# A change to a kernel

A Trainium2 kernel in raw Bass. Each change is traced through the code before it is run; then its result is given, and at the end why.

## The inputs

From the reference program:

~~~python
kernel_name = 'mk_flamingo_gated_d4_seqx_r8_8ba167'
~~~

The reference program's inputs, by name, type and shape:

~~~text
x: float32 [8, 100, 128]
ctx_1024: float32 [8, 1444, 128]
mask_1x1xSxS2_ik0: int32 [1, 1, 100, 1444]
mask_BxS2_bf1: bool [8, 1444]
g_xattn: float32 [4]
g_ffn: float32 [4]
L0_xattn_Wq: float32 [128, 128]
L0_xattn_bq: float32 [128]
L0_xattn_Wk: float32 [128, 128]
L0_xattn_bk: float32 [128]
L0_xattn_Wv: float32 [128, 128]
L0_xattn_bv: float32 [128]
L0_xattn_Wo: float32 [128, 128]
L0_xattn_bo: float32 [128]
L0_ffn_w_router: float32 [128]
L0_ffn_W1: float32 [128, 512]
L0_ffn_b1: float32 [512]
L0_ffn_W2: float32 [512, 128]
L0_ffn_b2: float32 [128]
L1_xattn_Wqkv: float32 [128, 384]
L1_xattn_bqkv: float32 [384]
L1_xattn_Wqkv_aux: float32 [128, 384]
L1_xattn_bqkv_aux: float32 [384]
L1_xattn_Wo: float32 [128, 128]
L1_xattn_bo: float32 [128]
L1_xattn_g: float32 [16]
L1_ffn_slot_init: float32 [64, 128]
L1_ffn_slot_scale: float32 [64, 1]
L1_ffn_w1: float32 [64, 256]
L1_ffn_b1: float32 [64]
L1_ffn_w2: float32 [64, 64]
L1_ffn_b2: float32 [64]
L1_ffn_gru_wih: float32 [384, 128]
L1_ffn_gru_whh: float32 [384, 128]
L1_ffn_gru_bih: float32 [384]
L1_ffn_gru_bhh: float32 [384]
L1_ffn_wv: float32 [128, 128]
L1_ffn_bv: float32 [128]
L1_ffn_wo: float32 [128, 128]
L1_ffn_bo: float32 [128]
L1_ffn_tau: float32 [1]
L2_xattn_ln_x_g: float32 [128]
L2_xattn_ln_x_b: float32 [128]
L2_xattn_ln_l_g: float32 [128]
L2_xattn_ln_l_b: float32 [128]
L2_xattn_qn_g: float32 [64]
L2_xattn_kn_g: float32 [64]
L2_xattn_Wq: float32 [128, 1024]
L2_xattn_Wkv: float32 [128, 2048]
L2_xattn_Wout: float32 [1024, 128]
L2_xattn_bout: float32 [128]
L2_ffn_W_fc: float32 [512, 128]
L2_ffn_ln_w: float32 [512]
L2_ffn_ln_b: float32 [512]
L2_ffn_W_proj: float32 [128, 512]
L3_xattn_Wq: float32 [128, 128]
L3_xattn_bq: float32 [128]
L3_xattn_Wk: float32 [128, 128]
L3_xattn_bk: float32 [128]
L3_xattn_Wv: float32 [128, 128]
L3_xattn_bv: float32 [128]
L3_ffn_uzman_embeddings: float32 [8, 128]
L3_ffn_W1: float32 [8, 128, 512]
L3_ffn_b1: float32 [8, 512]
L3_ffn_W2: float32 [8, 512, 128]
L3_ffn_b2: float32 [8, 128]
L3_ffn_onbellek_durumu: float32 [8]
~~~

## The kernel

This version passes the check below. Parts that the changes do not touch are left out, as marked.

~~~python
from contextlib import ExitStack
import concourse.bass as bass
from concourse import mybir
F32 = mybir.dt.float32
BF16 = mybir.dt.bfloat16
I32 = mybir.dt.int32
U8 = mybir.dt.uint8
ALU = mybir.AluOpType
ACT = mybir.ActivationFunctionType
AX = mybir.AxisListType
B, T, D = 8, 100, 128
H = 16
S2 = 1444
NCH = 12
CK = 121
LAST = S2 - (NCH - 1) * CK
# ... lines 17 to 24 left out
BANK = 512
LN_EPS = 1e-5
OFF = -1e30
GROUP = 4 * T
ROWS = [CK] * (NCH - 1) + [LAST]
FIRST_WEIGHTS = ("q0", "k0", "v0", "o0", "bq0", "bk0", "bv0", "bo0")
PAIR_OF_ONES = 1.0 + 0x3F80 / 2 ** 23
def flamingo(nc, A, out):
    ctx = ExitStack()
    with ctx:
        def sb(name, shape, dt=F32):
            return ctx.enter_context(nc.sbuf_tensor(name, shape, dt))
        sems = {}
        def sem(name):
            if name not in sems:
                sems[name] = ctx.enter_context(nc.semaphore(name))
            return sems[name]
# ... lines 42 to 49 left out
        ident = sb("ident", [128, 128])
        identb = sb("identb", [128, 128], BF16)
        low_rows = sb("low_rows", [32, 1])
        before = sb("before", [T, T])
        ones = sb("ones", [128, 128])
# ... lines 55 to 60 left out
        head_gates = sb("head_gates", [128, 2, H])
        ctxT = sb("ctxT", [D, (NCH + 1) * D])
        ctxk = sb("ctxk", [128, NCH + 1, D])
        M = sb("M", [128, 4 * GROUP])
        arena = sb("arena", [128, 13 * 1600])
        psum = ctx.enter_context(nc.psum_tensor("psum", [128, 8, BANK], F32))
# ... lines 67 to 84 left out
        Vo_w, o = carve(o, [128, NCH * H * 9])
        own_Vo_w, o = carve(o, [128, H * 9])
        P3, o = carve(o, [128, 3, 2 * GROUP])
        summed, o = carve(o, [128, GROUP])
        own_summed, o = carve(o, [128, GROUP])
        shares, o = carve(o, [T, 2, H])
# ... lines 91 to 99 left out
        Vo = Vo_w.rearrange("p (c h d) -> p c h d", c=NCH, h=H)
        own_Vo = own_Vo_w.rearrange("p (h d) -> p h d", h=H)
# ... lines 102 to 114 left out
        mB = sb("mB", [128, 4 * GROUP])
        xkT = sb("xkT", [D, S2 + T])
        qeff = sb("qeff", [D, H, T])
        Psum = sb("Psum", [128, 4 * GROUP])
        own_M = mB[0:T, :]
        kf = Psum[:, 0:S2]
        kr = qeff[:, :, :].rearrange("p h q -> p (h q)")[:, 0:S2]
        qf = Psum[:, 0:BT]
# ... lines 123 to 125 left out
        maski = Psum[:, 0:NCH * T]
# ... lines 127 to 139 left out
        qe3, o = carve(o, [D, BT + T])
        qkv3, o = carve(o, [T, B, 3 * D])
        q3c, o = carve(o, [D, T])
        P1, o = carve(o, [T, S2])
        PT3, o = carve(o, [128, NCH, T])
        AT3, o = carve(o, [D, T])
        y3, o = carve(o, [T, D])
        st3, o = carve(o, [T, 64])
        assert o <= w3a_off(), o
        S_all, _ = carve(0, [128, 13, 4 * GROUP])
        sq = Psum[:, 0:1024]
        stage = ctxT[:, :].rearrange("p (c d) -> p c d", c=NCH + 1)
        scratch = qeff[:, :, :].rearrange("p h q -> p (h q)")[:, 0:NCH * D].rearrange("p (c d) -> p c d", c=NCH)
        qn = xn[:, :, :].rearrange("p b d -> p (b d)")
        qnt = xnT[:, :].rearrange("p (t q) -> p t q", t=8)
        values2 = wideA[:, :, :].rearrange("p b d -> p (b d)")
# ... lines 156 to 161 stand in the diff
        kbias = sb("kbias", [128, B, NCH])
        kbc = sb("kbc", [128, NCH + 1])
        kmask = sb("kmask", [128, B, NCH], U8)
        block = ctx.enter_context(nc.Block())
        def bank(i, parts, cols):
            return psum[0:parts, i, 0:cols]
        def slot(s, parts, cols):
            return psum[0:parts, 2 * s:2 * s + 2, 0:cols]
        def bc(v, shape, at):
            return v.unsqueeze(at).broadcast_to(shape)
        def ternary_hidden(bb):
            if bb < 4:
                return hid[0:T, :, :].rearrange("p a b -> p (a b)")[:, bb * 512:(bb + 1) * 512]
            return (g0, g1, g2, g3)[bb - 4][0:T, :]
        class Ring:
            def __init__(self, name, size, plan):
# ... lines 178 to 197 left out
        class Uses:
            def __init__(self, name, uses, tail):
                self.uses, self.at = uses, {u[0:2]: n for n, u in enumerate(uses)}
# ... lines 201 to 206 left out
            def slot_of(self, *use):
                return self.uses[self.at[use]][2]
            def before_fill(self, pe, b, *use):
                n = self.at[use]
                same = [m for m, u in enumerate(self.uses) if u[2] == self.uses[n][2]]
                earlier = [m for m in same if m < n]
                m, lap = (earlier[-1], b) if earlier else (same[-1], b - 1)
                pe.wait_ge(self.emptied[self.uses[m][3]], self.emptied_count(lap, *self.uses[m][0:2]))
            def full_count(self, b, *use):
                return (b + 1) * self.nfull + self.at[use] + 1
            def emptied_count(self, b, *use):
                n = self.at[use]
                e = self.uses[n][3]
                return (b + 1) * self.per[e] + sum(u[3] == e for u in self.uses[:n + 1])
        def layer2_uses():
            order = [("norm", 0, "act")]
            for c in range(NCH + 1):
                if c < NCH:
                    order.append(("norm", c + 1, "act"))
                order += [("score", 2 * c, "dve"), ("score", 2 * c + 1, "act")]
            order += [("turn", 0, "dve"), ("turn", 1, "dve"), ("row", 0, "dve"), ("shift", 0, "act"), ("shift", 1, "act")]
            tail = [("context", 0, "act"), ("context", 1, "act"), ("query", 0, "dve"), ("turned", 0, "act"),
# ... lines 229 to 236 stand in the diff
        TURN, QUERY = 8, 10
        def attention_order(layer):
            units = [("max", 0, u, "dve") for u in range(2 * NCH)]
            head = []
            if layer == 1:
                head = [("max", 1, 0, "dve"), ("max", 1, 1, "dve")]
                units[16:16] = [("exp", 1, 0, "act"), ("exp", 1, 1, "act")]
                units[8:8] = [("turn", 1, 0, "dve"), ("turn", 1, 1, "dve"), ("row", 1, 0, "dve")]
            return (head + units
                    + [("turn", 0, 0, "dve"), ("turn", 0, 1, "dve"), ("keys", 0, 0, "act"), ("keys", 0, 1, "act"),
                       ("row", 0, 0, "dve"), ("values", 0, 0, "dve"), ("values", 0, 1, "dve")]
                    + [("exp", 0, u, "act") for u in range(2 * NCH)])
        FINISH = [(1, 5, 9), (1, 4, 7, 10)]
        OWN_WEIGHED, OWN_TAKEN = 19, 22
        ORDER = [attention_order(0), attention_order(1)]
# ... lines 252 to 256 left out
        def _(sp):
            sp.dma_start(x[:, :, :], A["x"].rearrange("b t d -> t b d")).then_inc(sem("first_loaded"), 16)
            for tile, name in ((ident, "c_ident"), (identb, "c_identb"), (low_rows, "c_low_rows"),
# ... lines 260 to 267 left out
            sp.dma_start(maski.bitcast(I32).rearrange("p (c q) -> p c q", c=NCH)[0:CK, 0:NCH - 1, :],
                         A["mask0"][0:(NCH - 1) * CK, :].rearrange("(c p) q -> p c q", p=CK)
                         ).then_inc(sem("first_loaded"), 16)
            sp.dma_start(maski.bitcast(I32).rearrange("p (c q) -> p c q", c=NCH)[0:LAST, NCH - 1, :],
                         A["mask0"][(NCH - 1) * CK:S2, :]).then_inc(sem("first_loaded"), 16)
# ... lines 273 to 277 left out
            with nc.allow_non_contiguous_dma(reason="a small mask, keys onto partitions"):
                for bb in range(B):
                    sp.dma_start(kmask[0:CK, bb, 0:NCH - 1],
                                 A["mask2"][bb, 0:(NCH - 1) * CK].rearrange("(c p) -> p c", p=CK)
                                 ).then_inc(sem("later_loaded"), 16)
                    sp.dma_start(kmask[0:LAST, bb, NCH - 1:NCH],
                                 A["mask2"][bb, (NCH - 1) * CK:S2].rearrange("(c p) -> p c", c=1)
                                 ).then_inc(sem("later_loaded"), 16)
            def load_keys(b, ctxk=ctxk):
                sp.dma_start(ctxk[0:CK, 0:NCH - 1, :],
                             A["ctx"][b, 0:(NCH - 1) * CK, :].rearrange("(c p) d -> p c d", p=CK)
                             ).then_inc(sem("ctx_keys_loaded"), 16)
                sp.dma_start(ctxk[0:LAST, NCH - 1, :], A["ctx"][b, (NCH - 1) * CK:S2, :]
                             ).then_inc(sem("ctx_keys_loaded"), 16)
            def stack_keys(layer, b, half):
                k0, k1 = (0, 6 * CK) if half == 0 else (6 * CK, S2)
                for r, part in enumerate(KEY_PART):
                    sp.dma_start(keys_st[16 * r:16 * r + 16, :, k0:k1], kparts[:, part, k0:k1]
                                 ).then_inc(sem(f"a{layer}_keys_stacked_{half}"), 16)
            def stack_queries(first, signal):
                for par in range(2):
                    for r, part in enumerate(QUERY_PART):
                        sp.dma_start(q1[16 * r + 8 * par:16 * r + 8 * par + 8, :, par * T:(par + 1) * T],
                                     qparts[64 * par:64 * par + 64, part, :][:, bass.ds(first, T)]
                                     ).then_inc(sem(signal), 16)
            def stack_own_keys(first, signal):
                for r, part in enumerate(KEY_PART):
                    sp.dma_start(own_keys_st[16 * r:16 * r + 16, :, :], own_kparts[:, part, :][:, bass.ds(first, T)]
# ... lines 306 to 383 left out
        def _(pe):
            def mm(o, l, r, start=True, stop=True, **k):
                return pe.matmul(o, l, r, start=start, stop=stop, skip_group_check=True, **k)
            def turn_xn(n):
                pe.wait_ge(sem("xn_ready"), n + 1)
                n = n if n < 4 else n - 1
                for half in range(2):
                    for i in range(4):
                        m = pe.transpose(bank(half, D, BANK)[:, i * T:(i + 1) * T], xn[:, 4 * half + i, :],
                                         ident[0:T, 0:T])
# ... lines 394 to 399 left out
            def attention(layer):
# ... lines 401 to 409 left out
                for c in range(NCH):
# ... lines 411 to 413 left out
                    m = mm(bank(bk, ROWS[c], BANK)[:, (c % 4) * D:(c % 4 + 1) * D],
                           ctxT[:, c * CK:c * CK + ROWS[c]], wv[:, :])
# ... lines 416 to 418 left out
                def finish(b, k):
# ... lines 420 to 422 left out
                    if k < layer + 1:
                        for j in range(4):
                            m = pe.transpose(bank(7, T, BANK)[:, j * 128:(j + 1) * 128],
                                             (summed, own_summed)[k][:, j * T:(j + 1) * T], ident[:, :])
                    elif k == layer + 1:
                        m = pe.transpose(bank(7, D, T), heads[:, :], ident[0:T, 0:T])
                    else:
                        mm(bank(7, T, D), headsT[:, :], wo[:, :], stop=False)
                        m = mm(bank(7, T, D), ones[0:1, 0:T], bo[0:1, :], start=False)
                    m.then_inc(sem(p + "heads_by_pe"), 1)
                with pe.Fori(0, B) as b:
                    def scores(n, g, u, q):
                        s = n % 3
                        c, hh = u // 2, u % 2
                        r = ROWS[c] if g == 0 else T
                        kst = keys_st if g == 0 else own_keys_st
                        masked = layer == 0
                        if masked:
                            for i in range(2):
                                mm(bank(2 * s + i, r, GROUP), identb[0:r, 0:r],
                                   bc(maskb[0:r, c, :], [r, 4, T], 1), stop=False)
                        for t in range(4):
                            m = mm(bank(2 * s + t // 2, r, GROUP)[:, (t % 2) * 2 * T:(t % 2 + 1) * 2 * T],
                                   kst[0:STACK, 4 * hh + t, c * CK:c * CK + r], q[0:STACK, 4 * hh + t, :],
                                   start=not masked)
                        m.then_inc(ring.full, 1)
                    def weigh(g, w, done):
                        c, hh = w // 2, w % 2
                        r = ROWS[c] if g == 0 else T
# ... lines 452 to 459 left out
                        for par in range(2):
                            for t in range(4):
# ... lines 462 to 464 left out
                                m = mm(psum[32 * t:32 * t + 9, 6 + g, col:col + T],
# ... lines 466 to 470 left out
                    for n, (kind, g, u, _) in enumerate(ORDER[layer]):
# ... lines 472 to 487 left out
                        elif kind == "turn":
                            r = CK if g == 0 else T
                            src = M if g == 0 else own_M
# ... lines 491 to 493 left out
                            for k in range(8):
                                h = 8 * u + k
                                m = pe.transpose(bank(2 * s + k // 4, T, BANK)[:, (k % 4) * CK:(k % 4) * CK + r],
                                                 src[0:r, h * T:(h + 1) * T], ident[0:r, 0:r])
                            m.then_inc(ring.full, 1)
                        elif kind == "row":
                            pe.wait_ge(sem(p + f"max_ready_{g}"), b + 1)
                            pe.transpose(bank(2 * s, 32, T), mx[:, g, :], ident[0:T, 0:T]).then_inc(ring.full, 1)
# ... lines 502 to 508 left out
                        elif kind == "values":
                            for k, c in enumerate(range(8) if u == 0 else range(8, NCH)):
                                m = mm(bank(2 * s + k // 4, ROWS[c], BANK)[:, (k % 4) * D:(k % 4 + 1) * D],
                                       ctxT[:, c * CK:c * CK + ROWS[c]], wv[:, :])
# ... lines 513 to 542 left out
            for bb in range(B):
# ... lines 544 to 546 left out
                m = mm(o, ones[0:1, 0:T], W["f0b2"][0:1, :], start=False)
# ... lines 548 to 559 left out
            mm(bank(2, D, 1), g0[0:NSLOT, 0:D], ones[0:NSLOT, 0:1])
            pe.transpose(bank(3, D, NSLOT), g0[0:NSLOT, 0:D], ident[0:NSLOT, 0:NSLOT]).then_inc(sem("slots_by_pe"), 1)
# ... lines 562 to 580 left out
            mm(bank(1, D, BANK), ones[0:T, :], big1[0:T, 0:B * NSLOT]).then_inc(sem("slots_by_pe"), 1)
            for bb in range(B):
                m = pe.transpose(bank(4 + bb // 4, NSLOT, BANK)[:, (bb % 4) * T:(bb % 4 + 1) * T],
                                 big1[0:T, bb * NSLOT:(bb + 1) * NSLOT], ident[0:T, 0:T])
            m.then_inc(sem("slots_by_pe"), 1)
            pe.wait_ge(sem("slots_by_dve"), STEP["gi_ready"])
            for g, bk in enumerate((2, 3, 6)):
                m = mm(bank(bk, D, BANK), W["f1wih"][:, g * D:(g + 1) * D], g3[:, :])
            m.then_inc(sem("slots_by_pe"), 1)
            pe.wait_ge(sem("slots_by_dve"), STEP["slots_new"])
            mm(bank(0, D, BANK), W["f1wv"][:, :], g2[:, :]).then_inc(sem("slots_by_pe"), 1)
            pe.wait_ge(sem("slots_by_act"), STEP["slot_values"])
            for bb in range(B):
                m = mm(bank(2 + bb // 4, NSLOT, BANK)[:, (bb % 4) * D:(bb % 4 + 1) * D],
                       g3[:, bb * NSLOT:(bb + 1) * NSLOT], W["f1wo"][:, :])
            m.then_inc(sem("slots_by_pe"), 1)
            pe.wait_ge(sem("slots_by_act"), STEP["slot_outputs"])
            for bb in range(B):
                o = bank(6 + bb // 4, T, BANK)[:, (bb % 4) * D:(bb % 4 + 1) * D]
                mm(o, hid[0:NSLOT, 1, bb * T:(bb + 1) * T], big2[0:NSLOT, bb * D:(bb + 1) * D], stop=False)
                m = mm(o, ones[0:1, 0:T], W["f1bo"][0:1, :], start=False)
# ... lines 602 to 607 stand in the diff
                ring.before_fill(pe, b, *use)
                return ring.slot_of(*use)
            def filled(m):
                m.then_inc(ring.full, 1)
            def turn_context(b):
                pe.wait_ge(sem("a2_keys_normalised"), b + 2)
                for half, chunks in enumerate((range(0, 8), range(8, 13))):
                    s = fill(b, "context", half)
                    for k, c in enumerate(chunks):
                        m = pe.transpose(bank(2 * s + k // 4, D, BANK)[:, (k % 4) * CK:(k % 4) * CK + rows[c]],
                                         stage[0:rows[c], c, :], ident[0:rows[c], 0:rows[c]])
                    filled(m)
            def project_queries(b):
                pe.wait_ge(ring.emptied["act"], ring.emptied_count(b, "context", 1))
                s = fill(b, "query", 0)
                for i in range(2):
                    m = mm(bank(2 * s + i, T, BANK), xkT[:, S2:S2 + T], W["q2"][:, i * BANK:(i + 1) * BANK])
                filled(m)
            def carry_queries(b):
                pe.wait_ge(sem("a2_q_normalised"), b + 2)
                s = fill(b, "turned", 0)
                for t in range(8):
                    m = pe.transpose(bank(2 * s + t // 4, D, BANK)[:, (t % 4) * T:(t % 4 + 1) * T],
                                     qn[:, t * D:(t + 1) * D], ident[0:T, 0:T])
# ... lines 632 to 641 left out
            def finish2(b, k):
                if k == 0:
                    pe.wait_ge(sem("a2_contexts_copied_by_dve"), b + 1)
                    pe.wait_ge(sem("a2_contexts_copied_by_act"), b + 1)
                    for h in range(H):
                        m = mm(bank(6 + h // 8, T, BANK)[:, (h % 8) * DH:(h % 8 + 1) * DH],
                               mB[:, h * T:(h + 1) * T], W["kv2"][:, H * DH + h * DH:H * DH + (h + 1) * DH])
                elif k == 1:
                    pe.wait_ge(sem("a2_heads_by_dve"), 2 * b + 1)
                    for t in range(8):
                        m = pe.transpose(bank(6 + t // 4, D, BANK)[:, (t % 4) * T:(t % 4 + 1) * T],
                                         values2[:, t * D:(t + 1) * D], ident[0:T, 0:T])
                else:
# ... lines 655 to 657 left out
                    m = mm(bank(6, T, D), ones[0:1, 0:T], W["bo2"][0:1, :], start=False)
# ... lines 659 to 666 left out
            with pe.Fori(0, B) as b:
                def norms(c):
# ... lines 669 to 671 left out
                    for i in range(2):
                        m = mm(bank(2 * s + i, rows[c], BANK), columns2(c), W["kv2"][:, i * BANK:(i + 1) * BANK])
# ... lines 674 to 676 left out
                for c in range(13):
                    if c < NCH:
                        norms(c + 1)
                    for half in range(2):
# ... lines 681 to 683 left out
                        for i in range(2):
                            j = 2 * half + i
                            m = mm(bank(2 * s + i, rows[c], GROUP), columns2(c), qeff[:, 4 * j:4 * j + 4, :])
# ... lines 687 to 689 left out
                for half in range(2):
                    pe.wait_ge(sem("a2_column_max"), 2 * b + half + 1)
                    s = fill(b, "turn", half)
                    for k in range(8):
                        h = 8 * half + k
                        m = pe.transpose(bank(2 * s + k // 4, T, BANK)[:, (k % 4) * CK:(k % 4 + 1) * CK],
                                         M[0:CK, h * T:(h + 1) * T], ident[0:CK, 0:CK])
# ... lines 697 to 699 left out
                filled(pe.transpose(bank(2 * s, 16, T), stat[0:T, 0, 0:16], ident[0:T, 0:T]))
                for half in range(2):
                    pe.wait_ge(sem("a2_shift_ready"), 2 * b + half + 1)
                    s = fill(b, "shift", half)
                    for i in range(2):
                        j = 2 * half + i
                        m = mm(bank(2 * s + i, 128, GROUP), ones[0:16, :], M[0:16, j * GROUP:(j + 1) * GROUP])
                    filled(m)
                last = [u for u in ring.uses[0:ring.nhead] if u[2] == 2][-1]
                for c in range(13):
                    r = rows[c]
                    pe.wait_ge(sem("a2_probs_ready"), b * 13 + c + 1)
                    if c == 0:
                        pe.wait_ge(ring.emptied[last[3]], ring.emptied_count(b, *last[0:2]))
                        pe.wait_ge(sem("a2_heads_by_dve"), 2 * b + 2)
                        pe.wait_ge(sem("a2_stage_copied"), b + 1)
# ... lines 716 to 721 stand in the diff
                        turn_context(b)
# ... lines 723 to 735 stand in the diff
            pe.wait_ge(sem("stages_by_dve"), STEP["ternary_sums"])
            mm(bank(2, 128, 2), ones[:, :], small[:, 16:18]).then_inc(sem("ternary_scale"), 1)
            turn_xn(5)
            pe.wait_ge(sem("stages_by_dve"), STEP["ternary_ready"])
            for bb in range(B):
                if bb >= 2:
                    pe.wait_ge(sem("f2_gelu"), bb - 1)
                mm(bank(2 + bb % 2, T, BANK), xnT[:, bb * T:(bb + 1) * T], W["f2fc"][:, :]
                   ).then_inc(sem("f2_hidden_psum"), 1)
            for bb in range(B):
                pe.wait_ge(sem("f2_normalised"), bb + 1)
                if bb >= 2:
                    pe.wait_ge(sem("f2_turned"), bb - 1)
                for f in range(4):
                    m = pe.transpose(bank(4 + bb % 2, 128, BANK)[:, f * T:(f + 1) * T],
                                     big1[0:T, (bb % 2) * 512 + f * 128:(bb % 2) * 512 + (f + 1) * 128],
                                     ident[0:T, 0:T])
# ... lines 753 to 778 left out
            with pe.Fori(0, B) as b:
                pe.wait_ge(sem("a3_exp"), b + 1)
                pe.wait_ge(sem("a3_turned_copied"), b + 1)
                for c in range(NCH):
                    m = pe.transpose(bank(4 + c // 4, ROWS[c], BANK)[:, (c % 4) * T:(c % 4 + 1) * T],
                                     P1[:, c * CK:c * CK + ROWS[c]], ident[0:T, 0:T])
# ... lines 785 to 789 left out
                for c in range(NCH):
                    m = mm(bank(7, D, T), ctxk[0:ROWS[c], c, :], PT3[0:ROWS[c], c, :], start=c == 0, stop=c == NCH - 1)
# ... lines 792 to 796 left out
            pe.transpose(bank(2, D, E3), g0[0:E3, 0:D], ident[0:E3, 0:E3]).then_inc(sem("experts_by_pe"), 1)
# ... lines 798 to 812 left out
            for bb in range(B):
                m = pe.transpose(bank(bb // 4, E3, BANK)[:, (bb % 4) * T:(bb % 4 + 1) * T],
                                 g2[0:T, bb * E3:(bb + 1) * E3], ident[0:T, 0:T])
# ... lines 816 to 835 left out
        def _(act):
# ... lines 837 to 848 left out
            def turned(n):
                root_of_rows()
                n = n if n < 4 else n - 1
                for half in range(2):
                    act.wait_ge(sem("xnT_in_psum"), 2 * n + half + 1)
                    act.copy(xnT[:, half * HALF:(half + 1) * HALF], bank(half, D, HALF)
# ... lines 855 to 857 left out
            def attention(layer):
# ... lines 859 to 867 left out
                def second_part(count):
                    act.wait_ge(sem(p + "keys_rest"), count)
                    act.copy(kparts[:, 1, :], kr).then_inc(sem(p + "key_parts_2"), 1)
# ... lines 871 to 883 left out
                with act.Fori(0, B) as b:
                    act.wait_ge(sem(p + "queries_stacked"), 16 * 12 * (b + 1))
                    for dst in (q2, own_q2)[0:layer + 1]:
                        i = act.copy(dst[0:SHIFT, :, :], q1[0:SHIFT, :, :])
# ... lines 888 to 890 left out
                    act.copy(Vo[:, :, :, 0:8], Vn.rearrange("p c (h d) -> p c h d", h=H)
                             ).then_inc(sem(p + "values_placed"), 1)
                    done = 0
                    for n, (kind, g, u, _) in enumerate(ORDER[layer]):
# ... lines 895 to 897 left out
                        if kind == "exp":
                            r = ROWS[u // 2] if g == 0 else T
# ... lines 900 to 902 left out
                            act.activation(P3[0:r, done % 3, :].rearrange("p (a k) -> p a k", a=2),
                                           slot(n % 3, r, GROUP), ACT.Exp).then_inc(ring.emptied["act"], 1)
# ... lines 905 to 939 left out
            act.copy(hid[0:NSLOT, 1, :].rearrange("p (a k) -> p a k", a=2), slot(2, NSLOT, HALF)
# ... lines 941 to 952 left out
            act.copy(big2[0:NSLOT, :].rearrange("p (a k) -> p a k", a=2), slot(1, NSLOT, BANK)
# ... lines 954 to 959 left out
            act.sem_inc(sem("a2_contexts_copied_by_act"), 1)
# ... lines 961 to 963 left out
            def take_norms(b, r, c, at):
                act.wait_ge(sem("a2_squares_summed"), event(b, c))
                act.activation(n2[0:r, at, :], n2[0:r, at, :], ACT.Sqrt).then_inc(sem("a2_norms"), 1)
            def copy_context(b):
                act.wait_ge(ring.full, ring.full_count(b, "context", 0))
                act.copy(xkT[:, 0:8 * CK].rearrange(pair, a=2), slot(ring.slot_of("context", 0), D, 4 * CK)
# ... lines 970 to 972 left out
                act.copy(xkT[:, S2:S2 + T], bank(2 * s + 1, D, T))
                act.copy(xkT[:, 8 * CK:S2], bank(2 * s, D, S2 - 8 * CK)).then_inc(ring.emptied["act"], 1)
# ... lines 975 to 978 left out
            def carry(b):
# ... lines 980 to 983 left out
                for half in range(2):
                    act.wait_ge(ring.full, ring.full_count(b, "carried", half))
                    act.copy(qeff[:, 8 * half:8 * half + 8, :].rearrange("p (t a) q -> p a t q", a=2),
                             slot(ring.slot_of("carried", half), D, GROUP).rearrange("p a (t q) -> p a t q", t=4)
                             ).then_inc(ring.emptied["act"], 1)
            def place_context():
                act.copy(ctxk[:, :, :], stage).then_inc(sem("a2_stage_copied"), 1)
            def copy_values(b):
                act.wait_ge(sem("a2_heads_by_pe"), 3 * b + 2)
                act.copy(xnT[:, :].rearrange(pair, a=2), slot(3, D, HALF)).then_inc(sem("a2_heads_by_act"), 1)
# ... lines 994 to 997 left out
            with act.Fori(0, B) as b:
                rows = ROWS + [T]
                def square_keys(c):
                    act.wait_ge(ring.full, ring.full_count(b, "norm", c))
                    act.activation(sq[0:rows[c], :].rearrange(pair, a=2), slot(ring.slot_of("norm", c), rows[c], BANK),
                                   ACT.Square).then_inc(ring.emptied["act"], 1)
                square_keys(0)
                take_norms(b, rows[0], 0, 0)
                for c in range(13):
                    r = rows[c]
# ... lines 1008 to 1010 left out
                    for half, heads_of in ((0, range(ACT_HEADS)), (1, range(8))):
                        act.wait_ge(ring.full, ring.full_count(b, "score", 2 * c + half))
                        s = ring.slot_of("score", 2 * c + half)
                        for k in heads_of:
                            h = 8 * half + k
                            i = act.activation(S_all[0:r, c, h * T:(h + 1) * T],
                                               bank(2 * s + k // 4, r, GROUP)[:, (k % 4) * T:(k % 4 + 1) * T],
                                               ACT.Copy, scale=rk[0:r, c % 2, h:h + 1])
                        i.then_inc(sem("a2_scaled_by_act") if half == 0 else ring.emptied["act"], 1)
                    if c < NCH:
                        take_norms(b, rows[c + 1], c + 1, (c + 1) % 2)
                    if c == VALUES_TURNED + 1:
                        copy_values(b)
                act.activation(warm[:, :], ones[0:1, 0:1], ACT.Exp)
                for half in range(2):
                    act.wait_ge(ring.full, ring.full_count(b, "shift", half))
                    act.copy(mB[:, 2 * half * GROUP:(2 * half + 2) * GROUP].rearrange(pair, a=2),
                             slot(ring.slot_of("shift", half), 128, GROUP)).then_inc(ring.emptied["act"], 1)
                for half in range(2):
                    act.wait_ge(sem("a2_scores_shifted"), b * 14 + half + 1)
                    cols = slice(2 * half * GROUP, 2 * (half + 1) * GROUP)
                    i = act.activation(S_all[0:rows[0], 0, cols], S_all[0:rows[0], 0, cols], ACT.Exp,
                                       bias=kbc[0:rows[0], 0:1])
                i.then_inc(sem("a2_probs_ready"), 1)
                for c in range(13):
                    if c > 0:
                        act.wait_ge(sem("a2_scores_shifted"), b * 14 + c + 2)
                        act.activation(S_all[0:rows[c], c, :], S_all[0:rows[c], c, :], ACT.Exp,
                                       bias=kbc[0:rows[c], c:c + 1]).then_inc(sem("a2_probs_ready"), 1)
                    if c == CENTRE + 1:
                        square_context(b)
                    if c == VARIANCE + 1:
                        root_variances(b)
                    if c == TURN + 1:
                        copy_context(b)
                    if c == QUERY + 1:
# ... lines 1047 to 1052 stand in the diff
            copy_values(B)
            turned(5)
            for bb in range(B):
                act.wait_ge(sem("f2_hidden_psum"), bb + 1)
                act.activation(ternary_hidden(bb), bank(2 + bb % 2, T, BANK), ACT.Gelu).then_inc(sem("f2_gelu"), 1)
            root_of_rows()
            for bb in range(B):
                act.wait_ge(sem("f2_turned_psum"), bb + 1)
                act.copy(big2[:, (bb % 2) * 400:(bb % 2) * 400 + 400], bank(4 + bb % 2, 128, 4 * T)
                         ).then_inc(sem("f2_turned"), 1)
            turned(6)
            act.wait_ge(sem("q3T_psum"), 1)
            act.activation(q3T[:, :].rearrange("p (a k) -> p a k", a=2), slot(1, D, HALF), ACT.Identity,
                           bias=W["bq3"][:, 0:1]).then_inc(sem("stages_by_act"), 1)
            act.wait_ge(sem("qe3_psum"), 1)
            act.copy(qe3[:, 0:BT].rearrange("p (a k) -> p a k", a=2), slot(0, D, HALF)).then_inc(sem("stages_by_act"), 1)
            with act.Fori(0, B) as b:
# ... lines 1070 to 1077 left out
                act.copy(AT3[:, :], bank(7, D, T)).then_inc(sem("a3_context_copied"), 1)
# ... lines 1079 to 1095 left out
            act.copy(big2[0:E3, 0:BT].rearrange("p (a k) -> p a k", a=2), slot(0, E3, HALF)
# ... lines 1097 to 1100 left out
        def _(pool):
            def split_keys(layer, copied, count):
                p = f"a{layer}_"
                pool.wait_ge(*copied)
                pool.tensor_tensor(kr, kf, kparts[:, 0, :], ALU.subtract).then_inc(sem(p + "keys_rest"), 1)
                pool.wait_ge(sem(p + "key_parts_2"), count)
                pool.tensor_tensor(kparts[:, 2, :], kr, kparts[:, 1, :], ALU.subtract
                                   ).then_inc(sem(p + "keys_split"), 1)
            for layer in (0, 1):
                ring = rings[layer]
                split_keys(layer, (sem(f"a{layer}_key_parts_1"), 1), 1)
                with pool.Fori(0, B) as b:
                    split_keys(layer, (ring.emptied["act"], ring.emptied_count(b, position(layer, "keys", 0, 1))),
                               b + 2)
            def gain_and_bias(b):
                pool.wait_ge(sem("a2_stage_scaled"), b + 2)
                kk, ks = stage[:, 0:NCH, :], [128, NCH, D]
                pool.tensor_tensor(kk, kk, bc(W["lnxg"][:, :], ks, 1), ALU.mult).then_inc(sem("a2_gained"), 1)
                pool.wait_ge(sem("a2_gained"), b + 2)
# ... lines 1120 to 1135 stand in the diff
            def link(i):
                own[0] += 1
                i.then_inc(sem("dve_step"), 1)
                dve.wait_ge(sem("dve_step"), own[0])
            roots = [0]
            def invert_roots(at):
                dve.sem_inc(sem("variances_ready"), 1)
                roots[0] += 1
                dve.wait_ge(sem("deviations_ready"), roots[0])
                link(dve.reciprocal(at, at))
            def norm_rows(dst, src, parts, n, width, scratch, st):
                shape = [parts, n, width]
                link(dve.tensor_reduce(st[:, 0, 0:n], src, AX.X, ALU.add))
                link(dve.tensor_scalar(st[:, 1, 0:n], st[:, 0, 0:n], 1.0 / width, None, ALU.mult))
                link(dve.tensor_tensor(dst, src, bc(st[:, 1, 0:n], shape, 2), ALU.subtract))
                link(dve.tensor_tensor(scratch, dst, dst, ALU.mult))
# ... lines 1152 to 1165 left out
            link(dve.memset(ones[:, :], 1.0))
# ... lines 1167 to 1180 left out
            link(dve.tensor_scalar(maskb[0:CK, 0:NCH - 1, :], mi[0:CK, 0:NCH - 1, :], 0, OFF, ALU.is_equal, ALU.mult))
# ... lines 1182 to 1201 left out
            def attention(layer):
# ... lines 1203 to 1207 left out
                per = STEPS[layer]
                bv = W["bv0"] if layer == 0 else bv1
                nf = 3 + layer
                link(dve.memset(psum[:, 6:8, :], 1.0))
# ... lines 1212 to 1214 left out
                link(dve.tensor_copy(Vn[0:CK, 0:8, :].rearrange("p (a c) d -> p a (c d)", a=2), psum[0:CK, 4:6, :]))
                link(dve.tensor_copy(Vn[0:CK, 8:11, :].rearrange("p c d -> p (c d)"), bank(0, CK, 3 * D)))
# ... lines 1217 to 1223 left out
                def finish(b, k, step):
                    dve.wait_ge(sem(p + "heads_by_pe"), b * nf + k + 1)
                    if k < G:
                        turned = bank(7, T, BANK).rearrange("p (h d) -> p h d", h=H)
# ... lines 1228 to 1231 left out
                        i = dve.tensor_tensor(dst.rearrange("p (h d) -> p h d", h=H), turned[:, :, 0:8],
                                              bc(shares[:, k, :], [T, H, HD], 2), ALU.mult)
# ... lines 1234 to 1241 left out
                with dve.Fori(0, B) as b:
                    k = [0]
                    def step(i):
                        k[0] += 1
                        i.then_inc(own_sem, 1)
                        dve.wait_ge(own_sem, b * per + k[0])
                    if layer == 1:
                        step(dve.tensor_copy(own_Vo[0:T, :, 0:8],
                                             vs.rearrange("p b (h d) -> p (b h) d", h=H)[:, bass.ds(b * H, H), :]))
                    for n, (kind, g, u, _) in enumerate(ORDER[layer]):
# ... lines 1252 to 1255 left out
                        if kind == "max":
                            r = ROWS[u // 2] if g == 0 else T
                            dst = (M if g == 0 else own_M)[0:r, 800 * (u % 2):800 * (u % 2) + 800].rearrange(
                                "p (a k) -> p a k", a=2)
                            if u < 2:
                                i = dve.tensor_copy(dst, slot(s, r, GROUP))
                            else:
                                dve.wait_ge(ring.emptied["dve"], ring.emptied_count(b, position(layer, "max", g, u - 2)))
                                i = dve.tensor_tensor(dst, slot(s, r, GROUP), dst, ALU.max)
# ... lines 1265 to 1267 left out
                            if layer == 1 and g == 0 and u == OWN_TAKEN:
                                dve.wait_ge(sem(p + "probs_used"), b * used + 2 + 3)
                                dve.tensor_copy(own_summed[:, :], bank(7, 128, GROUP)).then_inc(sem(p + "sums_copied"), 1)
                        elif kind == "turn":
                            r = CK if g == 0 else T
                            places = mx[:, g, :].rearrange("p (a r h) -> p r h a", a=2, r=2)
                            for a in range(2):
                                src = bank(2 * s + a, T, 4 * CK).rearrange("p (h a k) -> p h a k", h=2, a=2)[:, :, :, 0:r]
# ... lines 1276 to 1292 left out
                        elif kind == "values":
                            if u == 0:
                                dve.wait_ge(sem(p + "values_placed"), b + 1)
                                dve.tensor_copy(Vn[0:CK, 0:8, :].rearrange("p (a c) d -> p a (c d)", a=2),
                                                slot(s, CK, BANK)).then_inc(ring.emptied["dve"], 1)
                            else:
                                step(dve.tensor_copy(Vn[0:CK, 8:11, :].rearrange("p c d -> p (c d)"),
                                                     bank(2 * s, CK, 3 * D)))
# ... lines 1301 to 1304 left out
                    dve.tensor_copy(summed[:, :], bank(6, 128, GROUP)).then_inc(sem(p + "sums_copied"), 1)
# ... lines 1306 to 1329 left out
            link(dve.tensor_tensor(tmp, sr, bc(ident[0:T, 0:T], sh, 1), ALU.mult))
# ... lines 1331 to 1487 left out
            per = STEPS[2]
# ... lines 1489 to 1491 left out
            def sum_squares(b, r, c, at, squares, step):
                step(dve.tensor_reduce(n2[0:r, at, :], squares[0:r, :].rearrange("p (h d) -> p h d", h=H), AX.X, ALU.add))
                step(dve.tensor_scalar(n2[0:r, at, :], n2[0:r, at, :], 1.0 / DH, 1e-16, ALU.mult, ALU.max))
                dve.sem_inc(sem("a2_squares_summed"), 1)
            def invert_norms(b, r, c, at, step):
                dve.wait_ge(sem("a2_norms"), event(b, c))
                step(dve.reciprocal(rk[0:r, at, :], n2[0:r, at, :]))
# ... lines 1499 to 1520 left out
            with dve.Fori(0, B) as b:
                k = [0]
                def step(i):
                    k[0] += 1
                    i.then_inc(sem("a2_dve_step"), 1)
                    dve.wait_ge(sem("a2_dve_step"), b * per + k[0])
                def square_sums(c):
                    dve.wait_ge(ring.emptied["act"], ring.emptied_count(b, "norm", c))
                    sum_squares(b, rows[c], c, c % 2, sq, step)
                rows = ROWS + [T]
                step(dve.tensor_copy(kbc[:, 0:NCH], kbias[:, :, :].rearrange("p b c -> p (b c)")[:, bass.ds(b * NCH, NCH)]))
                square_sums(0)
                invert_norms(b, rows[0], 0, 0, step)
                for c in range(13):
                    r = rows[c]
# ... lines 1536 to 1538 left out
                    mine = S_all[0:r, c, ACT_HEADS * T:8 * T]
                    step(dve.tensor_tensor(mine.rearrange("p (h q) -> p h q", q=T),
                                           bank(2 * ring.slot_of("score", 2 * c) + 1, r, GROUP)
# ... lines 1542 to 1545 left out
                    halves = [(M[0:r, j * 2 * GROUP:(j + 1) * 2 * GROUP], S_all[0:r, c, j * 2 * GROUP:(j + 1) * 2 * GROUP])
                              for j in range(2)]
                    for j, (m, new) in enumerate(halves):
# ... lines 1549 to 1558 left out
                    if c < NCH:
                        invert_norms(b, rows[c + 1], c + 1, (c + 1) % 2, step)
# ... lines 1561 to 1565 left out
                for half in range(2):
                    dve.wait_ge(ring.full, ring.full_count(b, "turn", half))
                    step(dve.tensor_reduce(stat[0:T, 0, 8 * half:8 * half + 8].rearrange("p (a h) -> p a h", a=2),
                                           slot(ring.slot_of("turn", half), T, 4 * CK)
# ... lines 1570 to 1573 left out
                for half in range(2):
                    step(dve.tensor_tensor(M[0:16, 8 * half * T:8 * (half + 1) * T].rearrange("p (h q) -> p h q", h=8),
                                           bc(bank(2 * ring.slot_of("row", 0), 16, T), [16, 8, T], 1),
                                           bc(ident[0:16, 8 * half:8 * (half + 1)], [16, 8, T], 2), ALU.mult))
                    dve.sem_inc(sem("a2_shift_ready"), 1)
                dve.sem_inc(ring.emptied["dve"], 1)
                for half in range(2):
                    dve.wait_ge(ring.emptied["act"], ring.emptied_count(b, "shift", half))
                    cols = slice(2 * half * GROUP, 2 * (half + 1) * GROUP)
                    dve.tensor_tensor(S_all[0:rows[0], 0, cols], S_all[0:rows[0], 0, cols], mB[0:rows[0], cols],
                                      ALU.subtract).then_inc(sem("a2_scores_shifted"), 1)
                for c in range(13):
                    r = rows[c]
                    if c > 0:
                        dve.tensor_tensor(S_all[0:r, c, :], S_all[0:r, c, :], mB[0:r, :], ALU.subtract
                                          ).then_inc(sem("a2_scores_shifted"), 1)
                    if c == CENTRE:
                        centre(b, step)
                        place_latents(b)
                    if c == VARIANCE:
# ... lines 1594 to 1609 stand in the diff
                dve.reciprocal(shares2[:, :], bank(2 * ring.slot_of("sum", 0), T, H)).then_inc(ring.emptied["dve"], 1)
                dve.wait_ge(ring.emptied["dve"], ring.emptied_count(b, "sum", 0))
                assert k[0] == per, k[0]
            divide_values(B)
            take_output(B)
            dve.wait_ge(sem("a2_heads_by_dve"), 2 * (B + 1))
            link(dve.scalar_tensor_tensor(out=x[:, :, :], in0=wideB[:, 1:, :], scalar=gates[0:T, 2:3], in1=x[:, :, :],
                                          op0=ALU.mult, op1=ALU.add))
            link(dve.tensor_reduce(small[:, 16:17], W["f2fc"][:, :], AX.X, ALU.add, apply_absolute_value=True))
            link(dve.tensor_reduce(small[:, 17:18], W["f2proj"][:, :, :], AX.XY, ALU.add, apply_absolute_value=True))
            dve.sem_inc(sem("stages_by_dve"), 1)
            dve.wait_ge(sem("ternary_scale"), 1)
            link(dve.tensor_scalar(small[:, 18:20], bank(2, 128, 2), 1.0 / (4 * D * D), 1e-6, ALU.mult, ALU.add))
            link(dve.tensor_scalar(small[:, 20:22], small[:, 18:20], 0.5, None, ALU.mult))
            link(dve.tensor_scalar(small[:, 22:24], small[:, 18:20], -0.5, None, ALU.mult))
            for w, i in ((W["f2fc"][:, :], 0), (W["f2proj"][:, :, :].rearrange("p a b -> p (a b)"), 1)):
# ... lines 1626 to 1664 left out
            def shift3(b, step):
# ... lines 1666 to 1668 left out
                step(dve.tensor_reduce(st3[:, 40:44], psum[0:T, 0:4, 0:KQ], AX.X, ALU.max))
# ... lines 1670 to 1675 left out
            per = STEPS[3]
# ... lines 1677 to 1683 left out
            with dve.Fori(0, B) as b:
                k = [0]
                def step(i):
                    k[0] += 1
                    i.then_inc(sem("a3_dve_step"), 1)
                    dve.wait_ge(sem("a3_dve_step"), b * per + k[0])
# ... lines 1690 to 1696 left out
                dve.tensor_copy(PT3[0:CK, 0:8, :].rearrange("p (a c) q -> p a (c q)", a=2), slot(2, CK, GROUP))
                dve.tensor_copy(PT3[0:CK, 8:11, :].rearrange("p c q -> p (c q)"), bank(6, CK, 3 * T))
# ... lines 1699 to 1787 left out
def milestones(*names):
    return {name: i + 1 for i, name in enumerate(names)}
STEP = {}
STEP.update(milestones("key_mask_cleared", "layer0_setup", "q1_split", "layer1_setup", "stage_cleared", "latents_ready",
                       "ternary_sums", "ternary_ready", "arena_free_for_experts", "layer3_setup",
                       "y_ready"))
STEP.update(milestones("gates_ready", "head_gate_exp", "router_exp", "k1_ready", "q3T_ready", "qe3_ready"))
STEP.update(milestones("slots_turned", "slot_bias_psum", "f1_hidden_psum", "route_logits", "gh_psum", "slot_inputs",
                       "alpha_turned", "gx_psum", "slot_values_psum", "slot_outputs_psum"))
STEP.update(milestones("slots_scaled", "slot_mean", "slotsT_ready", "slot_bias", "logits_shifted", "alpha_ready",
                       "gi_ready", "gate_r_sum", "gate_z_sum", "gate_n_sum", "slots_new"))
STEP.update(milestones("logits_exp", "alphaT_ready", "gate_r_exp", "gate_z_exp", "gate_n_tanh", "slot_values",
                       "slot_outputs"))
STEP.update(milestones("experts_turned", "expert_scores", "expert_weights_psum", "expert_biases"))
STEP.update(milestones("squares_ready", "experts_normalised", "expert_columns", "expert_shifted", "expert_weights",
                       "expert_biases_taken"))
STEP.update(milestones("expert_exp", "expert_weights_turned"))
# ... lines 1805 to 1811 stand in the diff
    import numpy as np
    import ml_dtypes
    import concourse.bacc as bacc
    from concourse.bass_utils import run_bass_kernel_spmd
    v = {k: np.asarray(a) for k, a in inputs.items()}
    def col(a, k=1):
        return a.reshape(k, -1).T
    def rep(a, n):
        return np.broadcast_to(a.reshape(1, -1), (n, a.size))
    p = {}
    p["x"] = v["x"]
    p["ctx"] = v["ctx_1024"]
    p["ctxT"] = v["ctx_1024"].transpose(0, 2, 1)
    p["mask0"] = v["mask_1x1xSxS2_ik0"][0, 0].T
    p["mask2"] = v["mask_BxS2_bf1"].view(np.uint8)
    p["gates"] = rep(np.concatenate([v["g_xattn"], v["g_ffn"]]), 128)
# ... lines 1828 to 1834 left out
    def places(a):
        n = a.shape[0] // H
# ... lines 1837 to 1890 left out
    p["w_k2T"] = v["L2_xattn_Wkv"][:, 0:H * DH].reshape(D, 8, 128).transpose(2, 1, 0)
# ... lines 1892 to 1920 left out
~~~

## The check

Each version is built for the chip and then run in the instruction-level simulator with its race detector on. The run must end, and the outputs must be finite and agree with the reference within bounds. A version can fail by a data race, a semaphore race, a deadlock, NaN or inf, wrong values, a read of memory that it has not written, or a refusal by the build. The simulator fills memory that was never written with NaN and refuses most reads of bytes that still belong to an earlier tile.

## Change 1, to the kernel above

~~~diff
--- before.py
+++ after.py
@@ -156,6 +156,7 @@
         values2T = xnT[:, :].rearrange("p (t q) -> p t q", t=8)
         attended2 = wideB[:, :, :].rearrange("p b d -> p (b d)")
         shares2 = sb("shares2", [T, 16])
+        totals = M[:, 0:4 * T].rearrange("p (j q) -> p j q", j=4)
         warm = sb("warm", [1, 1])
         n2 = sb("n2", [128, 2, 16])
         rk = sb("rk", [128, 2, 16])
@@ -229,8 +230,6 @@
                     ("carried", 0, "act"), ("carried", 1, "act"), ("sum", 0, "dve")]
             return ([(k, i, n % 3, e) for n, (k, i, e) in enumerate(order)]
                     + [(k, i, n % 2, e) for n, (k, i, e) in enumerate(tail)], len(order))
-        DVE_SUMS = (6, 9, 12)
-        POOL_SUMS = [c for c in range(NCH + 1) if c not in DVE_SUMS]
         VALUES, VALUES_TURNED, PROJECTED = 1, 4, 7
         CENTRE, VARIANCE, SCALE = 0, 3, 5
         ACT_HEADS = 4
@@ -602,6 +601,7 @@
             m.then_inc(sem("ffn1_out"), 1)
             ring = rings[2]
             rows = ROWS + [T]
+            one_of_32 = ident[:, :].rearrange("p (j k) -> p j k", j=4)[:, :, 0]
             def columns2(c):
                 return xkT[:, min(c * CK, S2):min(c * CK, S2) + rows[c]]
             def fill(b, *use):
@@ -716,6 +716,10 @@
                     for j in range(4):
                         m = mm(bank(4 + j, D, GROUP), ctxk[0:r, c, :], S_all[0:r, c, j * GROUP:(j + 1) * GROUP],
                                start=c == 0, stop=c == 12)
+                    for h in range(H):
+                        at = 32 * (h % 4)
+                        m = mm(psum[at:at + 32, 4 + h // 4, GROUP:GROUP + T], ones[0:r, 0:32],
+                               S_all[0:r, c, h * T:(h + 1) * T], start=False, stop=c == 12)
                     if c == 12:
                         m.then_inc(sem("a2_keys_used"), 1)
                     if c == TURN:
@@ -723,13 +727,11 @@
                     if c == QUERY:
                         project_queries(b)
                 carry_queries(b)
-                pe.wait_ge(sem("a2_pool_summed"), (len(POOL_SUMS) - 1) * (b + 1))
-                pe.wait_ge(sem("a2_dve_summed"), b + 1)
+                pe.wait_ge(sem("a2_totals_copied_by_dve"), b + 1)
+                pe.wait_ge(sem("a2_totals_copied_by_act"), b + 1)
                 s = fill(b, "sum", 0)
-                for h in range(H):
-                    for part, tile in enumerate((Psum, M)):
-                        m = mm(bank(2 * s, T, H)[:, h:h + 1], tile[0:CK, h * T:(h + 1) * T], ones[0:CK, 0:1],
-                               start=h + part == 0, stop=part == 1)
+                for j in range(4):
+                    m = mm(bank(2 * s, T, H)[:, 4 * j:4 * j + 4], totals[:, j, :], one_of_32, start=j == 0)
                 filled(m)
             for k in range(3):
                 finish2(B, k)
@@ -1047,6 +1049,8 @@
                         square_queries(b)
                 carry(b)
                 act.wait_ge(sem("a2_keys_used"), b + 1)
+                act.copy(totals[:, 2:4, :], psum[:, 6:8, GROUP:GROUP + T]
+                         ).then_inc(sem("a2_totals_copied_by_act"), 1)
                 act.copy(mB[:, 2 * GROUP:4 * GROUP].rearrange(pair, a=2), slot(3, D, GROUP)
                          ).then_inc(sem("a2_contexts_copied_by_act"), 1)
                 place_context()
@@ -1120,16 +1124,7 @@
                 pool.tensor_tensor(kk, kk, bc(W["lnxb"][:, :], ks, 1), ALU.add).then_inc(sem("a2_keys_normalised"), 1)
             gain_and_bias(-1)
             with pool.Fori(0, B) as b:
-                for k, c in enumerate(POOL_SUMS[1:]):
-                    r = (ROWS + [T])[c]
-                    pool.wait_ge(sem("a2_probs_ready"), b * 13 + c + 1)
-                    if k > 0:
-                        pool.wait_ge(sem("a2_pool_summed"), b * (len(POOL_SUMS) - 1) + k)
-                    before_c = S_all[0:r, 0, :] if k == 0 else Psum[0:r, :]
-                    pool.tensor_tensor(Psum[0:r, :], before_c, S_all[0:r, c, :], ALU.add
-                                       ).then_inc(sem("a2_pool_summed"), 1)
-                    if c == SCALE - 1:
-                        gain_and_bias(b)
+                gain_and_bias(b)
         @block.vector
         def _(dve):
             own = [0]
@@ -1594,16 +1589,10 @@
                         variance(b, step)
                     if c == SCALE:
                         scale(b, step)
-                    if c == DVE_SUMS[1] + 2:
-                        r = rows[DVE_SUMS[0]]
-                        dve.wait_ge(sem("a2_probs_ready"), b * 13 + DVE_SUMS[1] + 1)
-                        step(dve.tensor_tensor(M[0:r, :], S_all[0:r, DVE_SUMS[0], :], S_all[0:r, DVE_SUMS[1], :], ALU.add))
                 normalise_queries(b, step)
-                r = rows[DVE_SUMS[2]]
-                dve.wait_ge(sem("a2_probs_ready"), b * 13 + DVE_SUMS[2] + 1)
-                dve.tensor_tensor(M[0:r, :], M[0:r, :], S_all[0:r, DVE_SUMS[2], :], ALU.add
-                                  ).then_inc(sem("a2_dve_summed"), 1)
                 dve.wait_ge(sem("a2_keys_used"), b + 1)
+                dve.tensor_copy(totals[:, 0:2, :], psum[:, 4:6, GROUP:GROUP + T]
+                                ).then_inc(sem("a2_totals_copied_by_dve"), 1)
                 dve.tensor_copy(mB[:, 0:2 * GROUP].rearrange(pair, a=2), slot(2, D, GROUP)
                                 ).then_inc(sem("a2_contexts_copied_by_dve"), 1)
                 dve.wait_ge(ring.full, ring.full_count(b, "sum", 0))
@@ -1805,7 +1794,7 @@
 SHIFT, STACK = 16 * 6, 16 * 6 + 4
 KEY_PART = (0, 0, 0, 1, 1, 2)
 QUERY_PART = (0, 1, 2, 0, 1, 0)
-STEPS = [9, 16, 82, 12]
+STEPS = [9, 16, 81, 12]
 def w3a_off():
     return 128 * 0 + 4 * BT + 3 * 1024 + 4 * 512
 def kernel(**inputs):
~~~

### Trace

1. Hunks in order.
- Hunk 1: `totals` is a view of `M[:, 0:400]` as [128, 4, 100]; no new tile.
- Hunk 2: `DVE_SUMS` and `POOL_SUMS` are dropped.
- Hunk 3: `one_of_32` is a [128, 4] view of `ident`, columns 0, 32, 64, 96.
- Hunk 4: for each chunk c, 16 new matmuls go into PSUM banks 4 to 7, columns 400:500, at partitions 0/32/64/96. `a2_keys_used` now rides on the last of these.
- Hunk 5: PE waits on two new semaphores, and the "sum" use becomes four matmuls.
- Hunk 6: ACT copies banks 6 and 7 into `totals[:, 2:4]`.
- Hunk 7: the Pool loop keeps only `gain_and_bias(b)`.
- Hunk 8: DVE loses two adds and their waits, and copies banks 4 and 5 into `totals[:, 0:2]`.
- Hunk 9: `STEPS[2]` goes from 82 to 81.

2. Shapes of the new matmuls. `ones[0:r, 0:32]` is K=r, M=32; the moving operand `S_all[0:r, c, h*T:(h+1)*T]` is r by 100. The output is 32 partitions by 100 columns. r is 121, then 113 at c=11 (1444 − 1331), then 100 at c=12. Columns 400:500 end inside the bank's 512 fp32. The context matmul of the bank uses columns 0:400, so nothing overlaps.

3. Is output partition 96 legal? The Trainium skill's TensorE page has the column tile follow the output's start partition, at 0/32/64/96. Here `at` is 0, 32, 64 or 96 with exactly 32 rows. The kernel already writes `psum[32 * t:32 * t + 9, 6 + g, ...]` with t up to 3, though the end of that call is left out, so whether it passes an explicit tile position is not printed. The new call passes none. The hardware rule is met; how the builder derives the position is not shown, and it stays as a residual risk.

4. Written bits. Is `start=False` at c=0 safe? At c=0, `start=c==0` runs first for j=0..3, each with D=128 output partitions. The PSUM page says such a matmul clears the bits of the whole 2 KiB bank on every quadrant it touches, so columns 400:500 of all four quadrants are clear in banks 4 to 7. Then h=0 overwrites bank 4, quadrant 0; h=5 overwrites bank 5, quadrant 1; h=15 overwrites bank 7, quadrant 3. No two heads share bank and quadrant. At c=1, `start` is False on the context matmuls, nothing is cleared, and both outputs accumulate. Stale columns in banks 4 and 5 are overwritten, not added.

5. Does another start hit banks 4 to 7 during c=0..12? `turn_context(b)` at c=8 and `project_queries(b)` at c=10 use tail slots `n % 2`, so banks 0 to 3. Tail positions: context 0, 1; query 2; turned 3; carried 4, 5; sum 6, giving sum slot 0, bank 0. `finish2` uses banks 6 and 7 for the previous batch, but before c=0 PE waits `a2_heads_by_dve` at 2*b+2, and that guard already protected the context accumulation in banks 6 and 7. No clear intervenes.

6. `a2_keys_used`. `m` at c=12 is now h=15's matmul, the last issued. TensorE matmuls complete in program order, so the increment covers every context and sum matmul. ACT waits b+1 before reading banks 6 and 7; DVE waits b+1 before reading banks 4 and 5. PE's subsequent work is in banks 0 to 3, and the two readers are on different banks, so there is no collision.

7. Reuse of banks 4 to 7 in the next trip. The totals copies precede "sum" by PE's own waits, `a2_totals_copied_by_dve` and `_by_act` at b+1, so no later PE write meets them. The contexts copies remain guarded as before by lines that did not change; the new copies add no later reader.

8. Meaning of the four final matmuls. `totals[:, j, :]` is lhsT [128, 100], `one_of_32` is [128, 4]. Output column k gives `totals[32k, j, q]`, since `ident[p, 32k]` is 1 only at p=32k. That is bank 4+j, quadrant k, hence head 4j+k, written to column 4j+k: head 6 is bank 5, quadrant 2, column 6. The old result had the same head in the same column. All 128 partitions of `totals` are written, as each quadrant's 32 rows are, so zeros of `ident` never meet NaN. `start=j == 0` clears bank 0 once; j=1..3 find clear bits on disjoint columns and overwrite.

9. `M` hazards. DVE maxima write M, PE's "turn" and "shift" read it. Does ACT's new write of `M[:, 200:400]` cross them? ACT has passed `a2_keys_used`, which PE raises after the shift matmuls; the DVE writes of `M[0:16, ...]` preceded `a2_shift_ready`. Both are ordered. In the next trip DVE writes M again only after `dve.wait_ge(ring.full, ring.full_count(b, "sum", 0))`, raised by the last reading matmul; that wait also carries ACT's write, because PE waited on it. Old M also held non-maxima after a trip, so the next trip could not have depended on its contents.

10. Could PE wait for ever on ACT's copy? ACT reaches it after `carry(b)`, which needs "carried" fills. Sum is slot 0, and `before_fill` for it already waits for carried 0 to be emptied. The fills are counted in list order, so both carried fills come before sum. `a2_keys_used` was raised before `carry_queries`. DVE reaches its copy after `normalise_queries`, which the old add also followed. No cycle appears.

11. Pool. `gain_and_bias(b)` waits `a2_stage_scaled` at b+2: 1 before the loop, 2 at b=0, 9 at b=7. DVE raises it in `scale` at c=5, with no dependence on Pool sums. PE's `turn_context` at c=8 waits `a2_keys_normalised` b+2, matched once per call. The multiply and add keep their `a2_gained` wait. Stage ordering comes from the scale semaphore rather than the removed waits.

12. Removed waits. Did DVE's `a2_probs_ready` at 13 protect `kbc`, rewritten next trip? PE waits for probability 13 before its c=12 matmuls, so `a2_keys_used` implies it. `S_all` now has PE as its only reader after exp, and both writers pass `a2_keys_used`. `Psum` (as `sq`) loses its Pool writer. No printed line still waits on `a2_pool_summed` or `a2_dve_summed`. Two semaphores leave and two enter.

13. Step count. Exactly one `step(...)` was removed, the add at c=11; the final add used `then_inc` on another semaphore. 82 − 1 = 81 agrees with `assert k[0] == per`.

14. Operand checks on the copies: [128, 2, 100] fp32 from PSUM to a [128, 2, 100] slice of M, legal for ACT and DVE, with one PSUM input each.

15. Weighing. No fault was found. The riskiest access is the `start=False` sum at c=0, closed by the preceding `start=c==0` over all four quadrants of each bank; next is the write at partition 96, legal by the hardware rule, with the builder's derivation unseen. Forecast: the version passes.

Verdict before the run: it passes the check (chance of passing: 77 in 100).

### Result

The version passed the check. It also gave the right result on a Trainium2 chip.

## Why change 1 passed

A near version failed with a data race:

~~~text
PsumBankConflict: PSUM bank conflict (core 0): Activation READ(psum) and the earlier DVE READ(psum) both use PSUM bank 6, partitions 0-31, and nothing orders them: the earlier instruction is DVE instruction #1104 and engine Activation is only synchronized with DVE instructions through #1103.
Prior Instruction I-6764 : DVE TensorCopy wait:S[a2_keys_used]>=R[DVE_tmp_6107] out=[dt.float32@M_set:[[1600, 128], [1, 400]]] in=[dt.float32@psum_set+2448:[[4096, 128], [512, 4], [1, 100]]]  update:S[a2_totals_copied]++1
[cut]
~~~

From that version to this one:

~~~diff
--- before.py
+++ after.py
@@ -728,5 +728,6 @@
                         project_queries(b)
                 carry_queries(b)
-                pe.wait_ge(sem("a2_totals_copied"), b + 1)
+                pe.wait_ge(sem("a2_totals_copied_by_dve"), b + 1)
+                pe.wait_ge(sem("a2_totals_copied_by_act"), b + 1)
                 s = fill(b, "sum", 0)
                 for j in range(4):
@@ -1049,4 +1050,6 @@
                 carry(b)
                 act.wait_ge(sem("a2_keys_used"), b + 1)
+                act.copy(totals[:, 2:4, :], psum[:, 6:8, GROUP:GROUP + T]
+                         ).then_inc(sem("a2_totals_copied_by_act"), 1)
                 act.copy(mB[:, 2 * GROUP:4 * GROUP].rearrange(pair, a=2), slot(3, D, GROUP)
                          ).then_inc(sem("a2_contexts_copied_by_act"), 1)
@@ -1589,5 +1592,6 @@
                 normalise_queries(b, step)
                 dve.wait_ge(sem("a2_keys_used"), b + 1)
-                dve.tensor_copy(totals, psum[:, 4:8, GROUP:GROUP + T]).then_inc(sem("a2_totals_copied"), 1)
+                dve.tensor_copy(totals[:, 0:2, :], psum[:, 4:6, GROUP:GROUP + T]
+                                ).then_inc(sem("a2_totals_copied_by_dve"), 1)
                 dve.tensor_copy(mB[:, 0:2 * GROUP].rearrange(pair, a=2), slot(2, D, GROUP)
                                 ).then_inc(sem("a2_contexts_copied_by_dve"), 1)
~~~

The place most likely to break is the read of the new totals in PSUM. The matmuls put them in banks 4 to 7, columns 400:500, beside the contexts, and both DVE and ACT empty those banks once `a2_keys_used` is raised.

In the near version DVE read all four banks with `dve.tensor_copy(totals, psum[:, 4:8, GROUP:GROUP + T])`. The message confirms this: offset 2448 is 4 × 512 + 400, with four banks of 100 columns. ACT waited only for `a2_keys_used` and then read banks 6 and 7 by `slot(3, D, GROUP)`, which is likely the unnamed later read. Nothing ordered it after DVE's copy, so the two collided in bank 6.

The passing version splits the copy by bank. DVE reads `psum[:, 4:6, ...]` and `slot(2, D, GROUP)`, banks 4 and 5. ACT reads `psum[:, 6:8, ...]` and `slot(3, D, GROUP)`, banks 6 and 7. Each bank has one reading engine, and PE waits for both new semaphores before "sum".

The deciding rule is in the message and also in the Trainium skill's PSUM page: two engines may not access one bank and quadrant at once, even when both read and the columns differ. The near version on a chip: not run.

The trace in hindsight. Step 6 decided it: ACT reads banks 6 and 7, DVE banks 4 and 5, so nothing collides, which is the point the near version failed on. Recounted and correct: 113 rows at c=11, sum in slot 0, 81 steps, head 6 in bank 5, quadrant 2. Step 3's doubt about partition 96 is settled, as the build accepted it and the chip gave the right result. Left-out lines carry parts of step 7 (where `finish2` is called next trip), step 10 (parts of `carry` and `carry_queries`) and step 11 (the body of `scale`). Step 15 ranks the written bits as riskiest; the near run shows the bank split was the closer danger.

To carry over. When a change adds a PSUM read beside data that two engines already empty, list which engine reads each bank: ScalarE and VectorE reads of one bank and quadrant need ordering even at disjoint columns, or a split by bank.
